# A change to a kernel

A Trainium2 kernel in raw Bass. Each change is traced through the code before it is run; then its result is given, and at the end why.

## The inputs

From the reference program:

~~~python
kernel_name = 'mk_seq_preln_d2_jaxref_r8_07df1a'
~~~

The reference program's inputs, by name, type and shape:

~~~text
L0_attn_x: float32 [4, 1024, 256]
L0_attn_W_Q: float32 [256, 256]
L0_attn_W_K: float32 [256, 256]
L0_attn_W_V: float32 [256, 256]
L0_attn_W_O: float32 [256, 256]
L0_ffn_gate_w: float32 [32, 256]
L0_ffn_gate_bias: float32 [32]
L0_ffn_fc1_w: float32 [128, 256]
L0_ffn_fc2_w: float32 [256, 128]
L0_ffn_w1: float32 [32, 128, 128]
L0_ffn_w2: float32 [32, 128, 128]
L0_ffn_shared_up_w: float32 [512, 256]
L0_ffn_shared_down_w: float32 [256, 512]
L1_attn_slope_rate: float32 [16, 1, 1]
L1_attn_w_qkv: float32 [256, 6144]
L1_attn_w_gate: float32 [256, 2048]
L1_attn_w_out: float32 [2048, 256]
L1_attn_rms_weight: float32 [2048]
L1_ffn_gate_weight: float32 [128, 256]
L1_ffn_gate_up_proj: float32 [48, 192, 256]
L1_ffn_down_proj: float32 [48, 256, 96]
L1_ffn_old_to_new: int32 [128]
~~~

## The kernel

This version passes the check below. Parts that the changes do not touch are left out, as marked.

~~~python
import itertools
from contextlib import ExitStack
import concourse.bass as bass
from concourse import mybir
F32 = mybir.dt.float32
F32R = mybir.dt.float32r
BF16 = mybir.dt.bfloat16
U32 = mybir.dt.uint32
I32 = mybir.dt.int32
ALU = mybir.AluOpType
ACT = mybir.ActivationFunctionType
AX = mybir.AxisListType
# ... lines 13 to 15 left out
BATCH, SEQ = 4, 1024
# ... lines 17 to 19 left out
CHUNKS = T // CHUNK
# ... lines 21 to 73 left out
def attention_inputs_phase(nc, a, x, X, raw, q_parts, k_parts, v_rows, QR, KR, V, ident, identb, mask_q):
    R, G8 = 2 * KD, CHUNKS
    with Phase(nc, "inp") as ph:
# ... lines 77 to 161 left out
        def _(act):
            act.preload_act_table(ACT.Sqrt)
            def roots(g):
                act.wait_ge(var_ready, g + 1)
                nc.scalar.activation(std[:, cols_of(g)], std[:, cols_of(g)], ACT.Sqrt).then_inc(std_ready, 1)
            def make_rows(g):
                if g >= 2:
                    act.wait_ge(transposed, g - 1)
                act.wait_ge(scale_ready, g + 1)
                for j, t in enumerate(tiles_of(g)):
                    ins = nc.scalar.activation(rows[:, g % 2, j, :], X[:, t, :], ACT.Identity,
                                               bias=shift[:, t:t + 1], scale=rstd[:, t:t + 1])
                ins.then_inc(rows_ready, 1)
# ... lines 175 to 197 left out
            roots(0)
            make_rows(0)
            roots(1)
# ... lines 201 to 203 left out
            make_rows(1)
            act.wait_ge(v_set, 1)
            for g in range(CHUNKS):
                if g + 2 < CHUNKS:
                    roots(g + 2)
# ... lines 209 to 217 left out
                if g + 2 < CHUNKS:
                    make_rows(g + 2)
# ... lines 220 to 223 left out
        def _(dve):
            def variances(g):
                if g % (XN // TPC) == 0:
                    dve.wait_ge(x_in[g // (XN // TPC)], 16)
                for t in tiles_of(g):
                    nc.vector.bn_stats(stats[:, t, :], X[:, t, :]).then_inc(stats_ready, 1)
                dve.wait_ge(stats_ready, (g + 1) * TPC)
                for t in tiles_of(g):
                    nc.vector.bn_aggr(mv[:, t, :], stats[:, t, :]).then_inc(mv_ready, 1)
                dve.wait_ge(mv_ready, (g + 1) * TPC)
                nc.vector.tensor_scalar(std[:, cols_of(g)], mv[:, cols_of(g), 1], 1.0e-5, None, ALU.add)\
                    .then_inc(var_ready, 1)
            def scales(g):
                dve.wait_ge(std_ready, g + 1)
                nc.vector.reciprocal(rstd[:, cols_of(g)], std[:, cols_of(g)]).then_inc(rstd_ready, 1)
                dve.wait_ge(rstd_ready, g + 1)
                nc.vector.scalar_tensor_tensor(shift[:, cols_of(g)], mv[:, cols_of(g), 0], -1.0, rstd[:, cols_of(g)],
                                               ALU.mult, ALU.mult).then_inc(scale_ready, 1)
# ... lines 242 to 253 left out
            variances(0)
            scales(0)
            variances(1)
            scales(1)
# ... lines 258 to 260 left out
            variances(2)
            for g in range(CHUNKS):
                if g + 2 < CHUNKS:
                    scales(g + 2)
                if g + 1 < CHUNKS:
                    make_low(g + 1)
                for r in range(R):
                    remainder(g, r)
                    if r == 1 and g + 3 < CHUNKS:
                        variances(g + 3)
# ... lines 271 to 315 left out
def score_phase(nc, q_parts, k_parts, v_rows, max_rows, QR, KR, V, AO, ident, identb, mask_q, slope, decays, kdec,
# ... lines 317 to 360 left out
    with Phase(nc, "score") as ph:
# ... lines 362 to 421 left out
        def _(pool):
# ... lines 423 to 463 left out
            for n in range(UNITS):
                for kind, part in TURN:
                    if kind == "M" and part[0] == NP - SHIFT and n + 1 < UNITS:
                        max_parts(n + 1)
                    if kind == "S" and part[1] == HG - 1 and CUTS[part[0] % NSTEPS]:
                        if part[0] < NSTEPS:
                            cut_future(n, part[0])
                        elif n + 1 < UNITS:
                            cut_future(n + 1, 0)
        @block.tensor
        def _(pe):
# ... lines 475 to 543 left out
            for n in range(UNITS):
                for kind, part in TURN:
                    if kind == "S" and part[0] < NSTEPS:
                        scores(n, *part)
                    elif kind == "S" and n + 1 < UNITS:
                        scores(n + 1, 0, part[1])
                    elif kind == "V":
                        values(n, *part)
                    elif kind == "M":
                        max_piece((n + 1) * NP + SHIFT + part[0])
                    elif kind == "R" and n + 1 < UNITS:
                        max_rows_out(n + 1)
                    elif kind == "O":
                        outputs(n, *part)
        @block.scalar
        def _(act):
            act.preload_act_table(ACT.Exp)
# ... lines 561 to 586 left out
            for n in range(UNITS):
                for kind, part in TURN:
                    if kind == "S" and part[0] < NSTEPS:
                        exps(n, *part)
                    elif kind == "S" and n + 1 < UNITS:
                        exps(n + 1, 0, part[1])
                    elif kind == "V" and part[0] in LAST_OF:
                        copy_out(n, LAST_OF.index(part[0]))
                    elif kind == "R" and n + 1 < UNITS:
                        max_row(n + 1)
        @block.vector
        def _(dve):
# ... lines 599 to 628 left out
            for n in range(UNITS):
                for kind, part in TURN:
                    if kind == "M":
                        max_piece((n + 1) * NP + SHIFT + part[0])
                    elif kind == "O":
# ... lines 634 to 651 left out
EXPERTS, LAT, INTER, SHARED = 32, 128, 128, 512
# ... lines 653 to 656 left out
def front_phase(nc, a, AO, X, LH, LL, first_w, roots, ident, out, odd, rows):
# ... lines 658 to 662 left out
    with Phase(nc, "front") as ph:
# ... lines 664 to 732 left out
        def _(sp):
# ... lines 734 to 750 left out
            for c in range(CHUNKS):
                sp.wait_ge(act_ro, c + 1)
                sp.dma_start(roots[c], rootT[:, c % 2]).then_inc(stored[c % 2], 16)
# ... lines 754 to 765 left out
        def _(pe):
# ... lines 767 to 785 left out
            def projection(g):
                pe.wait_ge(dve_al, g + 1)
                pe.wait_ge(wol_ready, 1)
                for t in range(TPC):
                    if t >= 2:
                        pe.wait_ge(dve_p, tile(g, t - 2) + 1)
                    elif g >= 3:
                        pe.wait_ge(dve_s, tile(g - 3, t + 2) + 1)
                    elif g >= 1:
# ... lines 795 to 825 left out
            def second(g):
                pe.wait_ge(act_su, (g + 1) * SB)
                pe.wait_ge(down_in, 16)
                for t in range(TPC):
                    if t >= 2:
                        pe.wait_ge(dve_s, tile(g, t - 2) + 1)
                    elif g + 2 < CHUNKS:
# ... lines 833 to 887 left out
        def _(act):
# ... lines 889 to 914 left out
            def normalise(g):
                act.wait_ge(var_ready, g + 1)
                nc.scalar.activation(std[:], std[:], ACT.Sqrt).then_inc(std_ready, 1)
# ... lines 918 to 931 left out
            def square_roots(b):
                act.wait_ge(positive, b + 1)
                nc.scalar.activation(root[:], root[:], ACT.Sqrt).then_inc(rooted, 1)
# ... lines 935 to 978 left out
        def _(dve):
# ... lines 980 to 1000 left out
            def variances(g):
                if g >= 1:
                    dve.wait_ge(lines_ready, g)
                for t in range(TPC):
                    dve.wait_ge(dve_p, tile(g, t) + 1)
                    nc.vector.bn_stats(stats[:, t, :], X[:, tile(g, t), :]).then_inc(stats_ready, 1)
                for t in range(TPC):
                    dve.wait_ge(stats_ready, tile(g, t) + 1)
                    nc.vector.bn_aggr(mv[:, t, :], stats[:, t, :]).then_inc(mv_ready, 1)
                dve.wait_ge(mv_ready, tile(g, TPC))
                ts(std[:], mv[:, :, 1], 1.0e-5, None, ALU.add).then_inc(var_ready, 1)
            def scales(g):
                dve.wait_ge(std_ready, g + 1)
                nc.vector.reciprocal(rstd[:], std[:]).then_inc(rstd_ready, 1)
                dve.wait_ge(rstd_ready, g + 1)
                nc.vector.scalar_tensor_tensor(shift[:], mv[:, :, 0], -1.0, rstd[:], ALU.mult, ALU.mult)\
                    .then_inc(scale_ready, 1)
# ... lines 1018 to 1076 left out
            for i in range(CHUNKS + 1):
# ... lines 1078 to 1092 left out
                if at_a is not None:
                    add_projection(at_a)
                    variances(at_a)
# ... lines 1096 to 1101 left out
                if at_a is not None:
                    scales(at_a)
# ... lines 1104 to 1123 left out
WG = 8
def experts_phase(nc, X, LH, LL, roots, views, wraw, fc2, W1H, W1L, W2H, W2L):
# ... lines 1126 to 1131 left out
    with Phase(nc, "experts") as ph:
# ... lines 1133 to 1157 left out
        def _(sp):
            def load(g, q):
                src = roots[bass.ds(g, 1), q * QE:(q + 1) * QE, :].rearrange("o e n -> o (e n)")
# ... lines 1161 to 1351 left out
def latent_moe_layer(nc, a, X, AO, held, ident, out, odd, rows):
    with ExitStack() as c:
        LH = c.enter_context(nc.sbuf_tensor("B_LH", [P, T], F32R))
        LL = c.enter_context(nc.sbuf_tensor("B_LL", [P, T], F32R))
        wraw = c.enter_context(nc.sbuf_tensor("B_wraw", [P, 2, 2, WG, P], F32))
        fc2 = c.enter_context(nc.sbuf_tensor("B_fc2", [P, D], F32))
        roots = nc.dram_tensor("B_roots", (CHUNKS, EXPERTS, CHUNK), F32, kind="Internal").ap()
        views = (a["L0_ffn_w1"].rearrange("e l i -> l e i"), a["L0_ffn_w2"].rearrange("e i l -> i e l"))
        first = [(wraw[:, 0, w], views[w][:, 0:WG, :]) for w in range(2)]
        first += [(fc2[:], a["L0_ffn_fc2_w"])]
        front_phase(nc, a, AO, X, LH, LL, first, roots, ident, out, odd, rows)
# ... lines 1363 to 1365 left out
        experts_phase(nc, X, LH, LL, roots, views, wraw, fc2, W1H, W1L, W2H, W2L)
def linear_attention_phase(nc, X, XH, XL, ident, raw, wo_raw, dec_in, w_qkv, w_gate, w_out, rms_w, decays, kdec, bdec,
                           acc, rs, x_rows, x_first, later):
    H, DH, BLK = LH, 128, LBLK
    NBLK = SEQ // BLK
    HD = H * DH
    B4 = BATCH
    with Phase(nc, "lin") as ph:
# ... lines 1374 to 1381 left out
        o2sum = ph.sb("o2sum", [P, NBLK, B4, BLK])
# ... lines 1383 to 1424 left out
        xh = XH[:].rearrange("p k (b c l) -> p k b c l", b=B4, c=NBLK)
        xl = XL[:].rearrange("p k (b c l) -> p k b c l", b=B4, c=NBLK)
        acc_v = acc[:].rearrange("p (b c) n -> p b c n", b=B4)
        x_v = X[:].rearrange("p (b c) n -> p b c n", b=B4)
        EARLY = 2
        rows = x_first.rearrange("p (u b) n -> p u b n", b=B4)
        RUNS_OF = ((0, EARLY), (EARLY, NBLK))
# ... lines 1432 to 1435 left out
        HP, TURNS = H // 2, 2 * NBLK
        LAST = NBLK - 1
# ... lines 1438 to 1440 left out
        def after(c, j):
            return (c, 1) if j == 0 else ((c + 1) % NBLK, 0)
# ... lines 1443 to 1445 left out
        def _(sp):
# ... lines 1447 to 1458 left out
            for c in range(NBLK):
                sp.dma_start(to_rows[c], x_v[:, :, c, :]).then_inc(saved_first if c < EARLY else saved_rest, 16)
# ... lines 1461 to 1475 left out
            def head_pair(g, following):
                for c, j in itertools.product(range(NBLK), range(2)):
# ... lines 1478 to 1480 left out
                    elif c1 < LAST:
                        key_rows(g, c1, j1)
                    elif (c1, j1) == (LAST, 0):
# ... lines 1484 to 1489 left out
            sp.wait_ge(saved_first, 16 * EARLY)
            sp.wait_ge(saved_rest, 16 * (NBLK - EARLY))
            sp.wait_ge(pe_t, KD * NBLK)
# ... lines 1493 to 1502 left out
            sp.wait_ge(k_in[0], 16 * QUADS * (HP * LAST + 2))
            sp.wait_ge(k_out[1], 16 * (HP * LAST + 1))
            sp.wait_ge(k_in[1], 16 * QUADS * (HP * LAST + 1))
        @block.gpsimd
        def _(pool):
            nc.gpsimd.memset(o2sum[:], 0.0).then_inc(sum_set, 1)
            pool.wait_ge(sum_set, 1)
            give_credit(pool, pool_qd, pool_sum)
            with pool.Fori(0, HP) as g:
                for c, j in itertools.product(range(NBLK), range(2)):
                    i = g * TURNS + 2 * c + j
                    pool.wait_ge(act_q, done(i))
                    pool.wait_ge(pe_o, done(i - 1))
                    if c == 0:
                        pool.wait_ge(dec_ready, g + 1)
                    nc.gpsimd.tensor_tensor(qd[:], qT[:, j],
                                            dec[:, j, 0:1, :].to_broadcast([P, B4, BLK]), ALU.mult).then_inc(pool_qd, 1)
                    pool.wait_ge(act_sq, done(i))
                    pool.wait_ge(pool_sum, done(i - 1))
                    nc.gpsimd.tensor_tensor(o2sum[:, c], o2sum[:, c], o2[:], ALU.add).then_inc(pool_sum, 1)
        @block.scalar
        def _(act):
            act.preload_act_table(ACT.Sqrt)
            give_credit(act, act_q, act_k, act_v, act_g, act_sq, act_goh)
            def roots(run):
                cols = slice(RUNS_OF[run][0] * B4, RUNS_OF[run][1] * B4)
                act.wait_ge(var_ready, run + 1)
                nc.scalar.activation(std[:, cols], std[:, cols], ACT.Sqrt).then_inc(std_ready, 1)
            def make_rows(c):
                act.wait_ge(scale_ready, 1 if c < EARLY else 2)
                if c >= 2:
                    act.wait_ge(pe_t, KD * (c - 1))
                for b in range(B4):
                    t = c * B4 + b
                    ins = nc.scalar.activation(rows[:, c % 2, b], x_v[:, b, c, :], ACT.Identity, bias=shift[:, t:t + 1],
                                               scale=rstd[:, t:t + 1])
                ins.then_inc(rows_ready, 1)
            def high(c, k):
                act.wait_ge(pe_t, KD * c + k + 1)
                nc.scalar.activation(xh[:, k, :, c, :], turned_rows(c, k), ACT.Copy).then_inc(act_xh, 1)
            def weights_high(load):
                act.wait_ge(w_in, (load + 1) * 64)
                act.wait_ge(pe_g, done(load * TURNS - 1))
                act.wait_ge(pe_v, done(load * TURNS - 1))
                for pair in PARTS:
                    nc.scalar.activation(WH[:, pair], raw[:, pair], ACT.Copy).then_inc(wh_ready, 1)
            def queries(n, u):
                act.wait_ge(pe_out1, done(n - 2))
                act.wait_ge(pool_qd, done(n - 2))
                act.wait_ge(pe_q, done(n))
                nc.scalar.activation(qT[:, u], PJ[:, 0], ACT.Silu).then_inc(act_q, 1)
            def keys(n, u):
                act.wait_ge(pe_k, done(n))
                nc.scalar.activation(kT[:, u], PJ[:, 1], ACT.Silu).then_inc(act_k, 1)
            def qk(n, u):
                queries(n, u)
                keys(n, u)
            def values(m, slot, half):
                act.wait_ge(pe_v, done(m))
                nc.scalar.activation(v[:, slot, 2 * half:2 * half + 2, :], VP[:], ACT.Silu).then_inc(act_v, 1)
            def gates(n, u):
                act.wait_ge(dve_go, done(n - 2))
                act.wait_ge(pe_g, done(n))
                nc.scalar.activation(gT[:, u], PJ[:, 0], ACT.Tanh, scale=0.5).then_inc(act_g, 1)
            def square(i):
                act.wait_ge(dve_go, done(i))
                act.wait_ge(pool_sum, done(i - 1))
                nc.scalar.activation(o2[:], O[:], ACT.Square).then_inc(act_sq, 1)
            def gated_high(i):
                act.wait_ge(pe_out1, done(i - 1))
                act.wait_ge(dve_go, done(i))
                nc.scalar.activation(goh[:], go[:], ACT.Copy).then_inc(act_goh, 1)
            roots(0)
            make_rows(0)
            weights_high(0)
            act.preload_act_table(ACT.Silu)
            for k in range(KD):
                high(0, k)
            make_rows(1)
            qk(0, 0)
# ... lines 1583 to 1602 stand in the diff
                        queries(i + 1, 1)
                        gated_high(i)
                        keys(i + 1, 1)
                        square(i)
                        gates(i + 1, 1)
                    elif c < LAST:
                        qk(i + 1, 1 - j)
                        gated_high(i)
                        square(i)
                        values(g * TURNS + 2 * (c + 1) + j, (c + 1) % 2, j)
                        gates(i + 1, 1 - j)
                    else:
                        weights_high(g + 1)
                        gated_high(i)
                        square(i)
                        qk(i + 1, 0)
# ... lines 1619 to 1624 stand in the diff
            act.wait_ge(mean_ready, 1)
            nc.scalar.activation(rs[:], rs[:], ACT.Sqrt).then_inc(root_ready, 1)
        @block.tensor
        def _(pe):
            give_credit(pe, pe_q, pe_k, pe_v, pe_g, pe_s, pe_o, pe_kv, pe_out0, pe_out1)
            def project(bank, w, c, j, sem):
                n = 0
                for a, x in ((WH, xh), (WH, xl), (WL, xh)):
                    for k in range(KD):
                        ins = nc.tensor.matmul(PJ[:, bank], a[:, w, k, j * DH:(j + 1) * DH], x[:, k, :, c, :],
                                               start=(n == 0), stop=(n == 3 * KD - 1))
                        n += 1
                ins.then_inc(sem, 1)
            def project_q(n, c, j, load):
                if (c, j) == (0, 0):
                    pe.wait_ge(wl_ready, 2 * load + 1)
                pe.wait_ge(act_g, done(n - 1))
                project(0, Q, c, j, pe_q)
            def project_k(n, c, j):
                pe.wait_ge(act_k, done(n - 1))
                project(1, K, c, j, pe_k)
            def project_qk(n, c, j, load):
                project_q(n, c, j, load)
                project_k(n, c, j)
            def project_g(n, c, j):
                pe.wait_ge(act_q, done(n))
                project(0, G, c, j, pe_g)
            def project_v(m, c, half, load):
                if c == 0:
                    pe.wait_ge(wl_ready, 2 * load + 2)
                pe.wait_ge(act_v, done(m - 1))
                for b in range(2):
                    n = 0
                    for x, a in ((xh, WH), (xl, WH), (xh, WL)):
                        for k in range(KD):
                            ins = nc.tensor.matmul(VP[:, b, :], x[:, k, 2 * half + b, c, :], a[:, V, k, :],
                                                   start=(n == 0), stop=(n == 3 * KD - 1))
                            n += 1
                ins.then_inc(pe_v, 1)
            def output(i, g, j):
                pe.wait_ge(dve_gol, done(i))
                pe.wait_ge(wo_ready, 2 * g + j + 1)
                for half in range(2):
                    pe.wait_ge(dve_acc[half], done(i - 1))
                    for b in range(2):
                        for n, (x, w) in enumerate(((goh, WOH), (goh, WOL), (gol, WOH))):
                            ins = nc.tensor.matmul(OUT[:, half, b, :], x[:, 2 * half + b, :], w[:, j],
                                                   start=(n == 0), stop=(n == 2))
                    ins.then_inc(pe_out[half], 1)
            def turn_rows(c, k):
                pe.wait_ge(rows_ready, c + 1)
                if c:
                    pe.wait_ge(dve_sd, done(2 * (c - 1)))
                    pe.wait_ge(dve_xl, KD * c + k)
                to = turned_rows(c, k)
                for b in range(B4):
                    ins = nc.tensor.transpose(to[:, b, :], rows[:, c % 2, b, k * P:(k + 1) * P], ident[:])
                ins.then_inc(pe_t, 1)
            for k in range(KD):
                turn_rows(0, k)
            pe.wait_ge(dve_xl, KD)
            project_qk(0, 0, 0, 0)
            project_v(0, 0, 0, 0)
            project_g(0, 0, 0)
            project_v(1, 0, 1, 0)
            def head_pair(g, first):
                for c, j in itertools.product(range(NBLK), range(2)):
                    i = g * TURNS + 2 * c + j
                    turning = first and j == 0 and c < LAST
                    if first and j == 1 and c < LAST:
                        pe.wait_ge(dve_xl, KD * (c + 2))
                    pe.wait_ge(act_k, done(i))
                    pe.wait_ge(dve_sd, done(i - 1))
                    for b in range(B4):
                        ins = nc.tensor.matmul(S[:, b, :], kT[:, j, b, :], qT[:, j, b, :], start=True, stop=True)
                    ins.then_inc(pe_s, 1)
                    if c < LAST:
                        project_qk(i + 1, c + j, 1 - j, g)
                        if turning:
                            turn_rows(c + 1, 0)
                    elif j == 0:
# ... lines 1706 to 1710 left out
                    pe.wait_ge(act_v, done(g * TURNS + 2 * c + 1))
                    pe.wait_ge(dve_sd, done(i))
                    pe.wait_ge(pool_qd, done(i))
                    pe.wait_ge(act_sq, done(i - 1))
                    for b in range(B4):
                        ins = nc.tensor.matmul(O[:, b, :], v[:, c % 2, b, j * DH:(j + 1) * DH], sd[:, b, :],
                                               start=True, stop=(c == 0))
                        if c:
                            ins = nc.tensor.matmul(O[:, b, :], kv[:, j, b, :], qd[:, b, :], start=False, stop=True)
                    ins.then_inc(pe_o, 1)
                    if c < LAST:
                        if (c, j) != (0, 0):
                            pe.wait_ge(dve_kv, g * STATES + 2 * c + j)
                        pe.wait_ge(dve_kd, done(g * STATES + 2 * c + j))
                        for b in range(B4):
                            ins = nc.tensor.matmul(KT[:, b, :], kd[:, b, :], v[:, c % 2, b, j * DH:(j + 1) * DH],
                                                   start=True, stop=True)
                        ins.then_inc(pe_kv, 1)
                        if turning:
                            turn_rows(c + 1, 1)
                            project_g(i + 1, c, 1)
                            output(i, g, 0)
                            pe.wait_ge(dve_xl, KD * (c + 2))
                            project_v(g * TURNS + 2 * (c + 1), c + 1, 0, g)
                        else:
                            project_v(g * TURNS + 2 * (c + 1) + j, c + 1, j, g)
                            project_g(i + 1, c + j, 1 - j)
                            output(i, g, j)
                    elif j == 0:
                        project_k(i + 1, c, 1)
                        project_g(i + 1, c, 1)
                    else:
                        project_qk(i + 1, 0, 0, g + 1)
                        project_v(i + 1, 0, 0, g + 1)
                        output(i, g, j)
                        project_g(i + 1, 0, 0)
                        project_v(i + 2, 0, 1, g + 1)
            head_pair(0, True)
            with pe.Fori(1, HP) as g:
                head_pair(g, False)
            pe.wait_ge(memsets, 1)
            pe.wait_ge(pool_sum, done(H * NBLK - 1))
            pe.wait_ge(act_v, done(H * NBLK + 1))
            VS = VP[:].rearrange("p b l -> p (b l)")
            for b in range(B4):
                for c in range(NBLK):
                    t = b * NBLK + c
                    ins = nc.tensor.matmul(VS[:, t:t + 1], o2sum[:, c, b, :], ones[:, 0:1], start=True, stop=True)
            ins.then_inc(pe_sum, 1)
        @block.vector
        def _(dve):
            nc.vector.memset(ones[:], 1.0).then_inc(memsets, 1)
            dve.wait_ge(rms_in, 16)
            give_credit(dve, dve_sd, dve_kd, dve_go, dve_gol, dve_acc0, dve_acc1)
            def weights_low(load, part):
                dve.wait_ge(wh_ready, 2 * load + part + 1)
                pair = PARTS[part]
                nc.vector.tensor_tensor(WL[:, pair], raw[:, pair], WH[:, pair].bitcast(F32), ALU.subtract)\
                    .then_inc(wl_ready, 1)
            def weights_out(load, heads):
                dve.wait_ge(wo_in, (load + 1) * 16)
                for j in range(2):
                    n = 2 * load + j + 1
                    nc.vector.tensor_scalar(WO[:, j], wo_raw[:, j], rms[:, heads[j]], 0.5, ALU.mult, ALU.mult)\
                        .then_inc(wo_scaled, 1)
                    dve.wait_ge(wo_scaled, n)
                    nc.vector.tensor_scalar(WOH[:, j], WO[:, j], 1.0, None, ALU.mult).then_inc(woh_ready, 1)
                    dve.wait_ge(woh_ready, n)
                    nc.vector.tensor_tensor(WOL[:, j], WO[:, j], WOH[:, j].bitcast(F32), ALU.subtract)\
                        .then_inc(wo_ready, 1)
            def add_output(i, c, new=False):
                if new:
                    dve.wait_ge(saved_first, 16 * EARLY)
                    if c >= EARLY:
                        dve.wait_ge(saved_rest, 16 * (NBLK - EARLY))
                for half in range(2):
                    dve.wait_ge(pe_out[half], done(i))
                    dve.wait_ge(dve_acc[half], done(i - 1))
                    dst = acc_v[:, 2 * half:2 * half + 2, c, :]
                    if new:
# ... lines 1791 to 1801 stand in the diff
                cols = slice(blocks[0] * B4, (blocks[-1] + 1) * B4)
                dve.wait_ge(mv_ready, cols.stop)
                nc.vector.tensor_scalar(std[:, cols], mv[:, cols, 1], 1.0e-5, None, ALU.add).then_inc(var_ready, 1)
            def scales(run):
                cols = slice(RUNS_OF[run][0] * B4, RUNS_OF[run][1] * B4)
                dve.wait_ge(std_ready, run + 1)
                nc.vector.reciprocal(rstd[:, cols], std[:, cols]).then_inc(rstd_ready, 1)
                dve.wait_ge(rstd_ready, run + 1)
                nc.vector.scalar_tensor_tensor(shift[:, cols], mv[:, cols, 0], -1.0, rstd[:, cols], ALU.mult, ALU.mult)\
                    .then_inc(scale_ready, 1)
            def low(c, k):
                dve.wait_ge(act_xh, KD * c + k + 1)
                nc.vector.tensor_tensor(xl[:, k, :, c, :], turned_rows(c, k), xh[:, k, :, c, :].bitcast(F32), ALU.subtract)\
                    .then_inc(dve_xl, 1)
            def key_blocks(i, g, c, j):
                dve.wait_ge(k_out[j], 16 * (g * LAST + c + 1))
# ... lines 1818 to 1833 stand in the diff
                    i, h = g * TURNS + 2 * c + j, g * 2 + j
                    turning = first and j == 0 and c < LAST
                    if (c, j) == (0, 0):
                        dve.wait_ge(pool_qd, done(i - 1))
                        dve.wait_ge(dve_sd, done(i - 1))
                        dve.wait_ge(dec_loaded, (g + 1) * 16)
                        nc.vector.tensor_scalar(dec[:], dec_in[:], 1.0, None, ALU.mult).then_inc(dec_ready, 1)
                        dve.wait_ge(dec_ready, g + 1)
                    dve.wait_ge(pe_s, done(i))
                    dve.wait_ge(pe_o, done(i - 1))
                    nc.vector.tensor_tensor(sd[:], S[:], dec[:, j, 1:2, :].to_broadcast([P, B4, BLK]),
                                            ALU.mult).then_inc(dve_sd, 1)
                    if c < LAST:
                        dve.wait_ge(k_in[j], 16 * QUADS * (g * LAST + c + 2))
                        if (c, j) != (0, 0):
                            dve.wait_ge(pe_kv, done(g * STATES + 2 * c + j - 1))
                        nc.vector.tensor_scalar(kd[:], krow[:, j], kdec[:, bass.ds(h, 1)], None, ALU.mult)\
                            .then_inc(dve_kd, 1)
                    c1, j1 = after(c, j)
                    if c1 < LAST and (c, j) != (LAST, 1):
# ... lines 1854 to 1859 stand in the diff
                    dve.wait_ge(pe_o, done(i))
                    dve.wait_ge(act_g, done(i))
                    dve.wait_ge(dve_gol, done(i - 1))
                    nc.vector.scalar_tensor_tensor(go[:], gT[:, j], 1.0, O[:], ALU.add, ALU.mult)\
                        .then_inc(dve_go, 1)
                    if c < LAST:
                        dve.wait_ge(pe_kv, done(g * STATES + 2 * c + j))
                        if c == 0:
                            nc.vector.tensor_copy(kv[:, j], KT[:]).then_inc(dve_kv, 1)
                        else:
                            dve.wait_ge(dve_kv, g * STATES + 2 * (c - 1) + j + 1)
                            nc.vector.scalar_tensor_tensor(kv[:, j], kv[:, j], bdec[:, bass.ds(h, 1)], KT[:],
                                                           ALU.mult, ALU.add).then_inc(dve_kv, 1)
                    if (c, j) == (LAST, 1):
                        add_output(i - 1, c, new=first)
                    if turning:
                        low(c + 1, 1)
                    dve.wait_ge(act_goh, done(i))
                    dve.wait_ge(pe_out1, done(i - 1))
                    nc.vector.tensor_tensor(gol[:], go[:], goh[:].bitcast(F32), ALU.subtract).then_inc(dve_gol, 1)
                    if (c, j) == (LAST, 1):
# ... lines 1881 to 1886 stand in the diff
            with dve.Fori(1, HP) as g:
                head_pair(g, False)
            dve.wait_ge(pe_sum, 1)
            nc.vector.tensor_scalar(rs[:], VP[:].rearrange("p b l -> p (b l)")[:, 0:TILES], 1.0 / HD, 1.0e-6,
                                    ALU.mult, ALU.add).then_inc(mean_ready, 1)
            dve.wait_ge(root_ready, 1)
            nc.vector.reciprocal(rs[:], rs[:])
def linear_attention_layer(nc, a, X, ident, decays, kdec, bdec, acc, rs, gate, o2n, x_rows, x_first):
    with ExitStack() as c:
        XH = c.enter_context(nc.sbuf_tensor("C_XH", [P, KD, T], F32R))
        XL = c.enter_context(nc.sbuf_tensor("C_XL", [P, KD, T], F32R))
        raw = c.enter_context(nc.sbuf_tensor("C_w", [P, 4, KD, 2 * P], F32))
        wo_raw = c.enter_context(nc.sbuf_tensor("C_w_out", [P, 2, D], F32))
        dec_in = c.enter_context(nc.sbuf_tensor("C_dec", [P, 2, 2, LBLK], F32))
        w_qkv, w_gate, w_out = a["L1_attn_w_qkv"], a["L1_attn_w_gate"], a["L1_attn_w_out"]
        later = [(gate[:], a["L1_ffn_gate_weight"].rearrange("(k p) n -> p k n", p=P)),
                 (o2n[:], a["L1_ffn_old_to_new"].rearrange("(p o) -> p o", o=1))]
        linear_attention_phase(nc, X, XH, XL, ident, raw, wo_raw, dec_in, w_qkv, w_gate, w_out,
                               a["L1_attn_rms_weight"], decays, kdec, bdec, acc, rs, x_rows, x_first, later)
KEPT, OLD, WIDTH, CAP, TOP_D = 48, 128, 96, 96, 8
BLANKS = (T + 96) // 96
ROW = D + KEPT
SLOTS = 8
JOINS = 4
def ranking_phase(nc, raw, o2n, x_rows, x_first, acc, rs, ident, rows, out, idx):
    HI, LO = CAP // 8, 8
    EG = KEPT // 8
    COLS = TPC * KEPT
    ROUND = 1.5 * 2 ** 23
    TAKEN = -3.0e38
    with Phase(nc, "rank") as ph:
        x_rest = ph.sb("x_rest", [P, TILES - RT, D])
        stats = ph.sb("stats", [P, TILES, 6])
        mv = ph.sb("mv", [P, TILES, 2])
        std = ph.sb("std", [P, TILES])
        rstd = ph.sb("rstd", [P, TILES])
        shift = ph.sb("shift", [P, TILES])
        lines = ph.sb("lines", [P, 2, TPC, D])
        XH = ph.sb("XH", [P, 2, KD, CHUNK], F32R)
        XL = ph.sb("XL", [P, 2, KD, CHUNK], F32R)
        cols_i = ph.sb("cols_i", [P, KEPT], I32)
        cols = ph.sb("cols", [P, KEPT])
        known = ph.sb("known", [P, 1])
        perm = ph.sb("perm", [P, KEPT])
        GT = ph.sb("GT", [P, KD, P])
        GH = ph.sb("GH", [P, KD, KEPT], F32R)
        GL = ph.sb("GL", [P, KD, KEPT], F32R)
        ones = ph.sb("ones", [P, P])
        absent = ph.sb("absent", [KEPT, 1])
        pen = ph.sb("pen", [KEPT, 1])
        lt = ph.sb("lt", [KEPT, CHUNK])
        eighths = ph.sb("eighths", [P, P], BF16)
        below = ph.sb("below", [P, P], BF16)
        place_i = ph.sb("place_i", [P, 1], I32)
        place = ph.sb("place", [P, 1])
        spare_i = ph.sb("spare_i", [CAP, 1], I32)
        spare = ph.sb("spare", [CAP, 1])
        step_i = ph.sb("step_i", [P, 1, HI, 8], I32)
        step_no = ph.sb("step_no", [P, 1, HI, 8], BF16)
        same_lo = ph.sb("same_lo", [CAP, 8])
        same_hi = ph.sb("same_hi", [CAP, HI])
        top = ph.sb("top", [P, TILES, 8])
        ntop = ph.sb("ntop", [P, TILES])
        left = ph.sb("left", [P, TPC, KEPT])
        sel = ph.sb("sel", [P, 2, TPC, KEPT], BF16)
        ex = ph.sb("ex", [P, 2, TPC, KEPT])
        es = ph.sb("es", [P, 3, TPC, KEPT])
        total = ph.sb("total", [P, 2, TPC, 1])
        w = ph.sb("w", [P, TILES, KEPT])
        tally = ph.sb("tally", [P, 3, KEPT], BF16)
        before = ph.sb("before", [P, 2, KEPT], BF16)
        u = ph.sb("u", [P, 2, COLS])
        t2 = ph.sb("t2", [P, COLS])
        hi = ph.sb("hi", [P, 2, COLS], BF16)
        lo = ph.sb("lo", [P, 2, COLS], BF16)
        A = ph.sb("A", [P, 3, TPC * EG, HI, 8], BF16)
        B = ph.sb("B", [P, 2, LO, COLS], BF16)
        BB = ph.sb("BB", [P, 3, 2 * LO, COLS], BF16)
        picked = ph.sb("picked", [CAP, EG * 2 * LO, 8])
        parts = ph.sb("parts", [CAP, EG, 2, LO])
# ... lines 1967 to 1991 left out
        def run_of(g):
            return [r for r, (first, _) in enumerate(VARY) if first == g]
# ... lines 1994 to 2162 left out
        def _(act):
            act.wait_ge(pe_gt, 1)
            nc.scalar.activation(GT[:].rearrange("p k n -> p (k n)"), tr[:, 0, 0:KD * P], ACT.Copy).then_inc(act_gt, 1)
            def roots(run):
                part = slice(VARY[run][0] * TPC, VARY[run][1] * TPC)
                act.wait_ge(var_ready, run + 1)
                nc.scalar.activation(std[:, part], std[:, part], ACT.Sqrt).then_inc(std_ready, 1)
            def make_lines(g):
                for run in run_of(g):
                    act.wait_ge(scale_ready, run + 1)
# ... lines 2173 to 2180 left out
            roots(0)
# ... lines 2182 to 2184 left out
            for i in range(STEPS):
                for run in run_of(i + 1):
                    roots(run)
# ... lines 2188 to 2227 left out
        def _(dve):
            tt, ts = nc.vector.tensor_tensor, nc.vector.tensor_scalar
            def statistics(g):
# ... lines 2231 to 2243 left out
                for run, (first, end) in enumerate(VARY):
                    if g + 1 == end:
                        dve.wait_ge(mv_ready, end * TPC)
                        part = slice(first * TPC, end * TPC)
                        ts(std[:, part], mv[:, part, 1], 1.0e-5, None, ALU.add).then_inc(var_ready, 1)
            def scales(run):
                part = slice(VARY[run][0] * TPC, VARY[run][1] * TPC)
                dve.wait_ge(std_ready, run + 1)
                nc.vector.reciprocal(rstd[:, part], std[:, part]).then_inc(rstd_ready, 1)
                dve.wait_ge(rstd_ready, run + 1)
                nc.vector.scalar_tensor_tensor(shift[:, part], mv[:, part, 0], -1.0, rstd[:, part],
                                               ALU.mult, ALU.mult).then_inc(scale_ready, 1)
# ... lines 2256 to 2264 left out
            scales(0)
# ... lines 2266 to 2286 left out
            for i in range(STEPS):
                for run in run_of(i + 1):
                    scales(run)
# ... lines 2290 to 2366 left out
def kept_experts_phase(nc, a, rows, out, odd, idx, ident):
# ... lines 2368 to 2370 left out
    with Phase(nc, "kept") as ph:
# ... lines 2372 to 2386 left out
        sums = (out, odd)
# ... lines 2388 to 2400 left out
        def _(pool):
# ... lines 2402 to 2406 left out
            def scatter(e):
                pool.wait_ge(dve_y, done(e))
                nc.gpsimd.indirect_dma_start(out=sums[e % 2],
# ... lines 2410 to 2475 left out
        def _(act):
            act.preload_act_table(ACT.Silu)
            give_credit(act, act_x, act_g)
            with act.Fori(0, KEPT // S) as i:
                for u in range(S):
# ... lines 2481 to 2487 left out
                    nc.scalar.activation(sg[:, b], GP[:, b, 0:CAP], ACT.Silu).then_inc(act_g, 1)
# ... lines 2489 to 2505 left out
def build_program(nc, a, out):
    x = a["L0_attn_x"].rearrange("b s d -> (b s) d")
    with ExitStack() as ctx:
# ... lines 2509 to 2517 left out
        odd = nc.dram_tensor("odd_sums", (T + SPARE, D), F32, kind="Internal").ap()
# ... lines 2519 to 2552 left out
~~~

## The check

Each version is built for the chip and then run in the instruction-level simulator with its race detector on. The run must end, and the outputs must be finite and agree with the reference within bounds. A version can fail by a data race, a semaphore race, a deadlock, NaN or inf, wrong values, a read of memory that it has not written, or a refusal by the build. The simulator fills memory that was never written with NaN and refuses most reads of bytes that still belong to an earlier tile.

## Change 1, to the kernel above

~~~diff
--- before.py
+++ after.py
@@ -1583,20 +1583,19 @@
             values(0, 0, 0)
             gates(0, 0)
             values(1, 0, 1)
-            act.preload_act_table(ACT.Sqrt)
-            roots(1)
-            act.preload_act_table(ACT.Silu)
             def head_pair(g, first):
                 for c, j in itertools.product(range(NBLK), range(2)):
                     i = g * TURNS + 2 * c + j
                     if first and j == 0 and c < LAST:
+                        if c == 1:
+                            make_rows(2)
                         qk(i + 1, 1)
                         high(c + 1, 0)
                         gated_high(i)
                         square(i)
                         high(c + 1, 1)
                         gates(i + 1, 1)
-                        if c + 2 < NBLK:
+                        if 1 <= c < NBLK - 2:
                             make_rows(c + 2)
                         values(g * TURNS + 2 * (c + 1), (c + 1) % 2, 0)
                     elif (c, j) == (LAST, 0):
@@ -1619,6 +1618,10 @@
                         values(i + 1, 0, 0)
                         gates(i + 1, 0)
                         values(i + 2, 0, 1)
+                    if first and (c, j) == (0, 1):
+                        act.preload_act_table(ACT.Sqrt)
+                        roots(1)
+                        act.preload_act_table(ACT.Silu)
             head_pair(0, True)
             with act.Fori(1, HP) as g:
                 head_pair(g, False)
@@ -1791,11 +1794,12 @@
                         nc.vector.tensor_copy(dst, OUT[:, half]).then_inc(dve_acc[half], 1)
                     else:
                         nc.vector.tensor_tensor(dst, OUT[:, half], dst, ALU.add).then_inc(dve_acc[half], 1)
-            def variances(run):
-                blocks = range(*RUNS_OF[run])
+            def sums(blocks):
                 for c in blocks:
                     for b in range(B4):
                         nc.vector.bn_stats(stats[:, c * B4 + b, :], x_v[:, b, c, :]).then_inc(stats_ready, 1)
+            def variances(run):
+                blocks = range(*RUNS_OF[run])
                 dve.wait_ge(stats_ready, B4 * (blocks[-1] + 1))
                 for t in range(blocks[0] * B4, (blocks[-1] + 1) * B4):
                     nc.vector.bn_aggr(mv[:, t, :], stats[:, t, :]).then_inc(mv_ready, 1)
@@ -1818,16 +1822,15 @@
                 dve.wait_ge(act_k, done(i))
                 nc.vector.transpose(kblk[:, j].rearrange("p b l -> p (b l)"), kT[:, j].rearrange("p b l -> p (b l)"))\
                     .then_inc(dve_kblk, 1)
+            sums(range(EARLY))
             variances(0)
             scales(0)
             weights_low(0, 0)
             for k in range(KD):
                 low(0, k)
             weights_low(0, 1)
+            key_blocks(0, 0, 0, 0)
             weights_out(0, (slice(0, 1), slice(1, 2)))
-            variances(1)
-            key_blocks(0, 0, 0, 0)
-            scales(1)
             dve.wait_ge(memsets, 1)
             def head_pair(g, first):
                 for c, j in itertools.product(range(NBLK), range(2)):
@@ -1854,6 +1857,12 @@
                         key_blocks(i + 1, g, c1, j1)
                     if turning:
                         low(c + 1, 0)
+                        if c == 0:
+                            sums((2,))
+                        elif c == 1:
+                            scales(1)
+                    if first and (c, j) == (0, 1):
+                        sums((5,))
                     if (c, j) == (LAST, 1):
                         weights_low(g + 1, 0)
                         weights_low(g + 1, 1)
@@ -1881,6 +1890,10 @@
                         key_blocks(i + 1, g + 1, 0, 0)
                     if (c, j) != (LAST, 0):
                         add_output(i, c, new=first and j == 0)
+                    if first and c == 0:
+                        sums(range(3, 5) if j == 0 else range(6, 8))
+                        if j:
+                            variances(1)
                     if (c, j) == (LAST, 1):
                         weights_out(g + 1, [bass.ds((h + 1 + k) % H, 1) for k in range(2)])
             head_pair(0, True)
~~~

### Trace

1. The hunks in order.
 - ACT: the preload/`roots(1)`/preload group leaves the prologue and now runs after the body of (c, j) = (0, 1). It touches `std`, `var_ready`, `std_ready`.
 - ACT: `make_rows(2)` moves from the end of turn (0, 0) to the start of turn (1, 0). `make_rows(3..7)` stay at the ends of turns c = 1..5, j = 0. It touches `rows`, `scale_ready`, `pe_t`, `rows_ready`.
 - DVE: `variances` is split and `sums(blocks)` takes the `bn_stats` part. It touches `stats`, `stats_ready`.
 - DVE prologue: `sums(range(EARLY))` is added, `key_blocks(0, 0, 0, 0)` goes before `weights_out`, and `variances(1)` and `scales(1)` are removed.
 - DVE head pair: after `low(c + 1, 0)` comes `sums((2,))` at c = 0 or `scales(1)` at c = 1, and `sums((5,))` runs at (0, 1).
 - DVE: after `add_output`, `sums(range(3, 5))` runs at (0, 0). At (0, 1) it is `sums(range(6, 8))` followed by `variances(1)`.

2. Constants. The moved sums cover blocks 2, 5, 3-4 and 6-7, so together with 0-1 they give 8 blocks, which agrees with `RUNS_OF` if NBLK = 8. SEQ = 1024 with a block of 128 gives the same. B4 = 4, so 32 `bn_stats`. `turn_rows(c+1, 0)` and `(c+1, 1)` per block make KD = 2.

3. Do the statistics still count correctly? `sums(range(2))` takes `stats_ready` to 8, and `variances(0)` waits B4*2 = 8. Then block 2 gives 12, blocks 3-4 give 20, block 5 gives 24, blocks 6-7 give 32. `variances(1)` waits 4*8 = 32, by which time every block is in. `mv_ready` goes to 32, `cols.stop` is 32, and `var_ready` becomes 2. The split of the blocks is harmless because the wait takes the total.

4. Does `add_output(0, 0, new=True)` overwrite data that a later sum reads? It writes only block c = 0 of `acc_v`, and the later sums read blocks 3 to 7 of `x_v`. Even if `acc` and `X` share bytes, the blocks are disjoint. `add_output(1, 0)` also touches only block 0. This closes.

5. Does the earlier `key_blocks(0, 0, 0, 0)` stall the prologue? It waits `act_k` done(0), from `keys(0, 0)` on ACT, which needs `pe_k`. PE's `project_qk(0,...)` waits `wl_ready` 1 and `dve_xl` 2. `weights_low(0, 0)` and `low(0, 0..1)` both stand earlier on DVE. Of the calls that wait, ACT before `qk(0, 0)` has only `roots(0)`, `make_rows(0)`, `weights_high(0)`, `high(0, k)` and `make_rows(1)`, and `make_rows(1)` needs `scale_ready` 1 from `scales(0)`. It closes.

6. Does `roots(1)` after ACT's turn (0, 1) get its input? It waits `var_ready` 2, issued at the end of DVE turn (0, 1). DVE there waits `act_goh` done(1) and `pe_out` done(1). ACT's turn (0, 1) has issued `qk(2, 0)`, `gated_high(1)`, `square(1)`, `values(3, 1, 1)` and `gates(2, 0)` before it. PE's `output(1, 0, 1)` follows `project_v(3,...)` and `project_g(2,...)`, whose waits are `act_v` done(2) and `act_q` done(2). All are served, so `std_ready` reaches 2 and ACT goes on to turn (1, 0).

7. ACT turn (1, 0), i = 2. The first call is `make_rows(2)`, whose first line is `act.wait_ge(scale_ready, 1 if c < EARLY else 2)`. With c = 2 and EARLY = 2 this is a wait for 2. Only `scales(run)` increments `scale_ready` among the printed lines. `scales(0)` gave 1, so the second comes from `scales(1)`. Does DVE reach `scales(1)` without anything ACT has yet to issue?

8. DVE turn (1, 0), i = 2. `pe_s` done(2) needs `act_k` done(2), from `qk(2, 0)` in ACT's turn (0, 1), and is served. Next, `after(1, 0)` is (1, 1), so c1 = 1 < LAST = 7 and `key_blocks(i + 1, g, c1, j1)` runs with i+1 = 3. It has `dve.wait_ge(act_k, done(i))`, that is done(3). That increment comes from `keys(3, 1)` inside `qk(i + 1, 1)`, which stands after `make_rows(2)` on ACT. ACT is held at `scale_ready` >= 2, so DVE is held here.

9. Could done(3) be met earlier? `act_k` gets its credit plus one increment per `keys` call, for n = 0, 1, 2 so far: n = 0 in the prologue, n = 1 in turn (0, 0), n = 2 in turn (0, 1). `project_k(n)` uses done(n-1) on the same counter, so done(3) requires the fourth `keys` call. It has not been issued.

10. A second, independent link exists past that point. The next DVE call is `low(2, 0)`, waiting `act_xh` KD*2 + 0 + 1 = 5. `high(0, 0..1)` and `high(1, 0..1)` give 4. The fifth is `high(2, 0)`, also after `make_rows(2)` on ACT. It waits `pe_t` 5, which needs `turn_rows(2, 0)`, which waits `rows_ready` 3, which is `make_rows(2)` itself. `scales(1)` stands after `low(2, 0)` in the `elif c == 1` branch. So block 2's low part must be computed before the scale that makes block 2's rows, a cycle on its own.

11. Does another engine break it? PE at i = 2 issues S and then `project_qk(3,...)`, and later `turn_rows(2, 0)`, which waits `rows_ready` 3. It increments neither `scale_ready` nor `act_k`. Pool only multiplies and adds. The removed prologue `scales(1)` was what set `scale_ready` to 2 before any head pair.

12. Does anything fail before turn (1, 0)? `roots(1)` writes `std` columns 8 to 31 after `var_ready` 2. `make_rows(1)` reads `shift` and `rstd` columns 4 to 7, which nothing later rewrites. No new PSUM access is added. The cycle does not depend on timing: ACT waits for `scale_ready` 2, and DVE waits for `act_k` done(3) and then `act_xh` 5, both behind ACT's wait. The forecast is a hang in the first head pair at block 1, on every schedule.

Verdict before the run: it deadlocks (chance of passing: 2 in 100).

### Result

The version deadlocked.

~~~text
DeadlockException: Deadlock detected!
simulate(): machine quiescent with 9 timeline(s) still parked — deadlock:
  Core 0: ACT waits for DVE, DVE waits for ACT.
  The program has branches, so an instruction said to be still to come may never run.
  Core 0: ACT is stuck at I-15405 (EventSemaphore, just before kernel.py:1537): lin_scale_ready (Sem145) is 1 and must be >= 2. DVE I-18873 (TensorScalarPtr, kernel.py:1814) would add 1, but comes 3 instructions after I-18867, where DVE is stuck.
  Core 0: DVE is stuck at I-18867 (StreamTranspose, kernel.py:1823): lin_act_k (Sem126) is 7 and must be >= 8. ACT I-15415 (Activation, kernel.py:1556) would add 1, but comes 7 instructions after I-15405, where ACT is stuck; 29 more instructions would add to it.
  Core 0: PL is stuck at I-15210 (EventSemaphore, just before kernel.py:1522): lin_act_sq (Sem129) is 6 and must be >= 7. ACT I-15423 (Activation, kernel.py:1570) would add 1, but comes 12 instructions after I-15405, where ACT is stuck; 29 more instructions would add to it.
  Core 0: SP is stuck at I-14751 (DMACopy, kernel.py:1469): lin_dve_kblk (Sem153) is 3 and must be >= 4. DVE I-18867 (StreamTranspose, kernel.py:1823) would add 1, but DVE is stuck at it; 25 more instructions would add to it.
  Core 0: PE is stuck at I-16292 (EventSemaphore, just before kernel.p
~~~

## Trying a fix

Steps 7, 8 and 10 found it: `lin_scale_ready` 1 against 2 is ACT's `make_rows(2)`; `lin_act_k` 7 against 8 is DVE's `key_blocks`, done(3). Both `key_blocks` and `low(2, 0)` wait behind `make_rows(2)`, so `scales(1)` must precede both; DVE already reaches that point.

~~~diff
--- before.py
+++ after.py
@@ -1853,4 +1853,6 @@
                         nc.vector.tensor_scalar(kd[:], krow[:, j], kdec[:, bass.ds(h, 1)], None, ALU.mult)\
                             .then_inc(dve_kd, 1)
+                    if first and (c, j) == (1, 0):
+                        scales(1)
                     c1, j1 = after(c, j)
                     if c1 < LAST and (c, j) != (LAST, 1):
@@ -1860,6 +1862,4 @@
                         if c == 0:
                             sums((2,))
-                        elif c == 1:
-                            scales(1)
                     if first and (c, j) == (0, 1):
                         sums((5,))
~~~

The failed run parks DVE at `key_blocks`, beyond the new place, while ACT has already issued `roots(1)`. So `std_ready` can reach 2, `scales(1)` can raise `scale_ready` to 2, and `make_rows(2)` then releases `keys(3, 1)` and `high(2, 0)`. Counts and memory stay as they were. The remaining risk is a race in the moved statistics that the deadlock hid; their columns are disjoint and their waits count all blocks, so it weighs little. Chance of passing: 90 in 100.

The patched version passed the check.

The run confirms that calling `scales(1)` after the `kd` multiply ends the deadlock and that no race then shows; the patched version was not run on a chip. The patch cures the fault: the second increment of `scale_ready` now precedes both DVE waits that rested on `make_rows(2)`. The split sums and the later `roots(1)` stay, and only the planned place of `scales(1)` behind `low(2, 0)` is given up.

## Why change 1 failed

The rule comes from the code: each engine runs its own stream in order, so two waits are never met when each needs an increment that stands behind the other. Before the change, the prologue's `scales(1)` stood ahead of every head-pair turn on DVE, which protected `make_rows(2)`. The Trainium skill's page on debugging hangs names an unsatisfiable set of waits as a cause of hangs, so a chip would hang too (not run).

The trace in hindsight. The trace's forecast was right, and steps 7, 8 and 10 decided it. Step 9's count of three `keys` calls fits the reported value if `give_credit`, whose body is left out, adds 4; `act_sq` after two `square` calls fits that too. The failed run never reached step 10's second link, at `low(2, 0)`; the patched version lacks it, since `scales(1)` now precedes that call. The constants in step 2, NBLK = 8 and KD = 2, are inferred from the printed calls, and the cycle at block 1 stands without their exact values.

To carry over. When a producer call is moved later in its engine's stream, list every wait that stands before it on its own engine, and check that none needs, directly or through another engine, an increment that the consumer issues after its own wait for that producer.
